# A change to a kernel

A Trainium2 kernel in raw Bass. Each change is traced through the code before it is run; then its result is given, and at the end why.

## The inputs

From the reference program:

~~~python
kernel_name = 'mk_xattn_ffn_d2_seqx_r8_9b742b'
~~~

The reference program's inputs, by name, type and shape:

~~~text
x: float32 [128, 64, 128]
ctx_1024: float32 [128, 64, 128]
mask_SxS2_ik0: int32 [64, 64]
mask_Bx1x1xS2_if1: int32 [128, 1, 1, 64]
L0_xattn_Wq: float32 [128, 128]
L0_xattn_bq: float32 [128]
L0_xattn_Wk: float32 [128, 128]
L0_xattn_bk: float32 [128]
L0_xattn_Wv: float32 [128, 128]
L0_xattn_bv: float32 [128]
L0_xattn_Wo: float32 [128, 128]
L0_xattn_bo: float32 [128]
L0_ffn_Wr: float32 [8, 128]
L0_ffn_Wqkv: float32 [8, 128, 384]
L0_ffn_Wo: float32 [8, 128, 128]
L1_xattn_sa_wq: float32 [128, 128]
L1_xattn_sa_bq: float32 [128]
L1_xattn_sa_wk: float32 [128, 128]
L1_xattn_sa_bk: float32 [128]
L1_xattn_sa_wv: float32 [128, 128]
L1_xattn_sa_bv: float32 [128]
L1_xattn_sa_wo: float32 [128, 128]
L1_xattn_sa_bo: float32 [128]
L1_xattn_ca_wq: float32 [128, 128]
L1_xattn_ca_bq: float32 [128]
L1_xattn_ca_wk: float32 [128, 128]
L1_xattn_ca_bk: float32 [128]
L1_xattn_ca_wv: float32 [128, 128]
L1_xattn_ca_bv: float32 [128]
L1_xattn_ca_wo: float32 [128, 128]
L1_xattn_ca_bo: float32 [128]
L1_xattn_ff_w1: float32 [128, 512]
L1_xattn_ff_b1: float32 [512]
L1_xattn_ff_w2: float32 [512, 128]
L1_xattn_ff_b2: float32 [128]
L1_xattn_g1: float32 [128]
L1_xattn_b1: float32 [128]
L1_xattn_g2: float32 [128]
L1_xattn_b2: float32 [128]
L1_xattn_g3: float32 [128]
L1_xattn_b3: float32 [128]
L1_ffn_router_w: float32 [16, 128]
L1_ffn_bias: float32 [16]
L1_ffn_gate_w: float32 [16, 128, 128]
L1_ffn_up_w: float32 [16, 128, 128]
L1_ffn_down_w: float32 [16, 128, 128]
L1_ffn_sh_gate_w: float32 [128, 256]
L1_ffn_sh_up_w: float32 [128, 256]
L1_ffn_sh_down_w: float32 [256, 128]
~~~

## The kernel

This version passes the check below. Parts that the changes do not touch are left out, as marked.

~~~python
from contextlib import ExitStack
import numpy as np
import concourse.bass as bass
from concourse import mybir
F32 = mybir.dt.float32
BF16 = mybir.dt.bfloat16
I32 = mybir.dt.int32
F32R = mybir.dt.float32r
ALU = mybir.AluOpType
ACT = mybir.ActivationFunctionType
AX = mybir.AxisListType
P = 128
D = 128
S = 64
BATCH = 128
# ... lines 16 to 18 left out
GB = 2 * TILES
TOK = TILES * P
NG = BATCH // GB
UNITS = 2 * TILES
HH = H // 2
# ... lines 24 to 27 left out
COLS = {}
# ... lines 29 to 52 left out
        self.a, self.at = a, at
# ... lines 54 to 73 left out
    last = len(layers) * NG - 1
# ... lines 75 to 83 left out
def attention_phase(nc, ps, C, x_res, y_res, x_in, ctx_in, key_mask, run, ahead=(), setup=None):
# ... lines 85 to 89 left out
    with ExitStack() as ctx:
        def sb(name, shape, dt=F32):
            return ctx.enter_context(nc.sbuf_tensor(f"{name}{a}", shape, dt))
        sem = ctx.enter_context(Signals(nc, f"a{a}_"))
        pk = C["pack"]
        ident, headmask = C["ident"], C["headmask"]
# ... lines 96 to 107 left out
        mx = sb("mx", [P, 2, HH])
# ... lines 109 to 133 left out
        NP = 4
# ... lines 135 to 148 left out
        prep_ready = sem("prep_ready")
        prep_copied = sem("prep_copied")
        s_ready = sem("s_ready")
        max_done = sem("max_done")
        shifted = sem("shifted")
        t_ready = sem("t_ready")
        e_ready = sem("e_ready")
# ... lines 156 to 176 left out
        passed = sem("passed")
# ... lines 178 to 222 left out
        def _(pool):
# ... lines 224 to 257 left out
            def step(g, s, first, of, before, after):
                if after:
                    inputs_of(after, g + 1, 1 - s, before)
                if not first:
                    finish(before, g - 1, 0)
                if after:
                    with_bias(after, g + 1, 1 - s, first)
                if not first:
                    finish(before, g - 1, 1)
                if not after:
                    finish(of, g, 0)
                    finish(of, g, 1)
            def prep(g, s, L):
                if L.a == 0:
                    pool.wait_ge(consts_set, 1)
                    pool.wait_ge(pack_loaded, 16)
                inputs_of(L, g, s, None)
                with_bias(L, g, s, True)
            in_layers(pool, layers, prep, step)
        @block.scalar
        def _(act):
            def norm_apply(L, g, s, two_before):
# ... lines 280 to 285 left out
                for t in range(TILES):
                    last = nc.scalar.activation(xn[:, s, t:t + 1, :], tiles_of(x_res, L.own(g), t, 1), ACT.Identity,
                                                bias=nmr[:, t:t + 1], scale=rstd[:, t:t + 1])
# ... lines 289 to 292 left out
            def spread_key(L, g, s, j):
                if j == 0:
                    act.wait_ge(prep_ready, nth(g, NP, L.nr("k")))
                last = nc.scalar.activation(kblk[:, s, :, j, :], by_batch(PREP), ACT.Identity, bias=L.bkm[:, j:j + 1],
                                            scale=headmask[:, j:j + 1])
# ... lines 298 to 327 left out
            def prep(g, s, L):
                if not L.cross:
                    norm_apply(L, g, s, None)
                for r in L.rounds:
                    if r == "xT":
                        if L.cross:
                            norm_apply(L, g, s, None)
                        copy_xT(L, g)
                    elif r == "k":
                        for j in range(HQ):
                            spread_key(L, g, s, j)
                    elif r == "q":
                        if L.a == 0:
                            copy_q(L, g, s)
                    else:
                        copy_v(L, g, s)
            def step(g, s, first, of, before, after):
                for v in range(UNITS):
                    if v > 0:
                        exps(g, v - 1)
                    elif not first:
                        exps(g - 1, UNITS - 1)
                    if v in (0, 4) and not first:
                        copy_onT(before, g - 1, v // 4)
                    if after:
                        prep_slot(after, g + 1, 1 - s, v)
                        if v == 2:
                            norm_apply(after, g + 1, 1 - s, before)
                if not after:
                    exps(g, UNITS - 1)
                    copy_onT(of, g, 0)
                    copy_onT(of, g, 1)
# ... lines 360 to 364 left out
        def _(dve):
# ... lines 366 to 455 left out
            def loaded_constants():
                dve.wait_ge(pack_loaded, 16)
                bias = COLS["a0"][0] + 5 * D
# ... lines 459 to 462 left out
            def later_constants():
                dve.wait_ge(rest_loaded, 16)
                for n in (1, 2):
                    bias = COLS[f"a{n}"][0] + 5 * D
                    nc.vector.tensor_scalar(C["bkm"][:, n, :], headmask, pk[:, bias + 1:bias + 2], None, ALU.mult
                                            ).then_inc(later_set, 1)
                nc.vector.tensor_copy(C["identb"].rearrange("p f k -> p (f k)"), C["ident4"]).then_inc(later_set, 1)
# ... lines 470 to 481 left out
            def prep(g, s, L):
                norm_stats(L, g, s)
                key_mask_of_next(L, g, s)
                copy_q(L, g, s)
# ... lines 486 to 529 left out
        def _(pe):
# ... lines 531 to 566 left out
                                nc.tensor.matmul(outs[w][64 * b:64 * b + 64, :], C["identb"][rows, hf, :],
                                                 C["qmask"][rows, hf, :].unsqueeze(1).broadcast_to((32, 2 * HQ, S)),
                                                 start=hf == 0, stop=False)
# ... lines 570 to 625 left out
            def prep(g, s, L):
                if L.a == 0:
                    pe.wait_ge(pack_loaded, 16)
                for v in range(UNITS):
                    prep_slot(L, g, s, v, True)
# ... lines 631 to 664 left out
def pipelined(eng, n, prep, step):
    prep(0, 0)
    step(0, 0, True, True)
    with eng.Fori(0, n // 2 - 1) as i:
        for s in (1, 0):
            step(i * 2 + (2 - s), s, False, True)
    step(n - 1, 1, False, False)
def two_halves(eng, n, prep, step):
    prep(0, 0)
    step(0, 0, True)
    with eng.Fori(0, n // 2 - 1) as i:
        for s in (1, 0):
            step(i * 2 + (2 - s), s, True)
    step(n - 1, 1, False)
def nth(g, n=1, k=0):
    return g * n + (k + 1)
# ... lines 681 to 684 left out
E, SH = 16, 2
K = E + SH
CH = 3
def late_phase(nc, ps, C, x_res, y_res, gate, up, down, loads, w_loaded, out):
    F = 4
    with ExitStack() as ctx:
        def sb(name, shape, dt=F32):
            return ctx.enter_context(nc.sbuf_tensor("late_" + name, shape, dt))
        sem = ctx.enter_context(Signals(nc, "late_"))
# ... lines 694 to 725 left out
        OTHERS = (5, 7, 9, 12)
        part = in_y(44, 4 * len(OTHERS)).rearrange("p (s t) d -> p s t d", t=TILES)
# ... lines 728 to 814 left out
        passed = sem("passed")
        block = ctx.enter_context(nc.Block())
        LOOPED = 4
        def relu_steps(eng, prep, step):
# ... lines 819 to 823 left out
            for g in range(LOOPED + 1, NG):
                step(g, g % 2, False, g + 1 < NG)
        def expert_steps(eng, step):
            step(0, 0, True, True)
            with eng.Fori(0, NG // 2 - 1) as i:
                for s in (1, 0):
# ... lines 830 to 837 stand in the diff
                sp.dma_start(buffer, array).then_inc(loaded, 16)
            for s in (0, 1):
                sp.sem_inc(stored[s], 1)
            with sp.Fori(0, NG // 2) as i:
# ... lines 842 to 846 left out
            for s in (0, 1):
                sp.wait_ge(stored[s], 16 * (NG // 2) + 1)
        @block.gpsimd
        def _(pool):
            def low_rows(g, s):
                pool.wait_ge(x_high, nth(g))
                pool.wait_ge(xT_copied, nth(g))
                nc.gpsimd.tensor_tensor(x_lo[:, s], xnT[:, s], x_hi[:, s], ALU.subtract).then_inc(x_split, 1)
            def split_weights(i):
                part = slice(i * CH, (i + 1) * CH)
# ... lines 857 to 860 left out
            def add_part(g, j):
# ... lines 862 to 864 left out
                nc.gpsimd.tensor_tensor(part[:, 0], part[:, 0], part[:, j], ALU.add).then_inc(part_added, 1)
            def total(g, s):
                pool.wait_ge(part_added, (g + 1) * (len(OTHERS) - 1))
                pool.wait_ge(acc_done, (g + 1) * (K - 1))
                nc.gpsimd.tensor_tensor(acc[:, s], acc[:, s], part[:, 0], ALU.add).then_inc(totals, 1)
# ... lines 870 to 872 left out
            def step(g, s, first, more):
                if more:
                    norm_power(g + 1)
                if not first:
                    total(g - 1, 1 - s)
                if more:
                    low_rows(g + 1, 1 - s)
                add_part(g, 1)
                add_part(g, 2)
                add_part(g, 3)
                if not more:
                    total(g, s)
# ... lines 885 to 887 left out
            def r_step(g, s, first, more):
# ... lines 889 to 893 left out
                nc.gpsimd.tensor_tensor(zg[:, :, :], z[:, :, :], across(C["g3"], TILES), ALU.mult).then_inc(zg_done, 1)
                pool.wait_ge(zg_done, nth(g))
                pool.sem_inc(passed, 1)
                if not first:
                    pool.wait_ge(x_done, g)
                    pool.sem_inc(passed, 1)
# ... lines 900 to 906 stand in the diff
                if type(g) is int and g == NORM_AT:
# ... lines 908 to 911 left out
        def _(act):
            def copy_xT(g, s):
                act.wait_ge(xT_ready, nth(g))
                nc.scalar.copy(x_hi[:, s], XB).then_inc(x_high, 1)
                nc.scalar.copy(xnT[:, s], XB).then_inc(xT_copied, 1)
            def route_exp(g, s):
                act.wait_ge(logits_ready, nth(g))
                nc.scalar.activation(ex[:, :], RB, ACT.Exp, scale=-1.0).then_inc(exp_done, 1)
            def high_weights(i):
                part = slice(i * CH, (i + 1) * CH)
                act.wait_ge(w_loaded[i], 48)
                nc.scalar.copy(gate_hi[:, part], gate[:, part])
                nc.scalar.copy(up_hi[:, part], up[:, part]).then_inc(w_high, 1)
            def weigh_expert(g, s, j, first):
# ... lines 926 to 933 left out
                for t in range(TILES):
                    last = nc.scalar.activation(part[:, j, t], YB[k % 2][:, t * D:(t + 1) * D], ACT.Copy,
                                                scale=comb[:, s, t, k - SH:k - SH + 1])
                last.then_inc(acc_done, 1)
            def step(g, s, first, more):
                for k in range(K):
                    act.wait_ge(g_ready, nth(g, K, k))
# ... lines 941 to 949 stand in the diff
            def copy_yT(g, s):
                act.wait_ge(yT_ready, nth(g))
                nc.scalar.copy(yT[:, s], RXB[s]).then_inc(yT_copied, 1)
# ... lines 953 to 955 left out
            def r_step(g, s, first, more):
                if more:
                    copy_rows(g + 1, 1 - s)
                for c in range(F):
# ... lines 960 to 962 left out
                    nc.scalar.activation(hT[:, c], HB[c], ACT.Relu, bias=b1[:, c:c + 1]).then_inc(relu_done, 1)
# ... lines 964 to 976 left out
        def _(pe):
            def make_xT(g, s):
                pe.wait_ge(xn_ready, nth(g))
                for t in range(TILES):
                    last = nc.tensor.transpose(XB[:, t * P:(t + 1) * P], xn[:, s, t, :], C["ident"])
                last.then_inc(xT_ready, 1)
# ... lines 983 to 988 left out
            def down_proj(g, k, first):
# ... lines 990 to 997 left out
                elif k == SH - 1:
                    if first:
                        pe.wait_ge(summed, NG)
# ... lines 1001 to 1011 left out
            def step(g, s, first, more):
                pe.wait_ge(x_split, nth(g))
                for k in range(K):
# ... lines 1015 to 1022 left out
                    if k >= 2:
# ... lines 1024 to 1032 stand in the diff
                    down_proj(g, K - 1, False)
            def r_prep(g, s):
                pe.wait_ge(yn_ready, nth(g))
                for t in range(TILES):
                    last = nc.tensor.transpose(RXB[s][:, t * P:(t + 1) * P], yn[:, s, t, :], C["ident"])
# ... lines 1038 to 1066 left out
        def _(dve):
            def add_to_x(g, s):
                dve.wait_ge(zb_done, nth(g))
                xs = tiles_of(x_res, g)
                nc.vector.tensor_tensor(xs, zb[:, s], xs, ALU.add).then_inc(x_done, 1)
            def r_step(g, s, first, more):
                if not first:
                    dve.wait_ge(z_done, g)
                dve.wait_ge(out_ready, nth(g))
# ... lines 1076 to 1081 stand in the diff
                last.then_inc(r_stats_done, 1)
                dve.wait_ge(r_stats_done, nth(g))
                dve.sem_inc(passed, 1)
# ... lines 1085 to 1094 stand in the diff
                dve.wait_ge(std_eps, nth(g))
                nc.vector.reciprocal(rs[:, :], se[:, :]).then_inc(r_rstd_done, 1)
                dve.wait_ge(r_rstd_done, nth(g))
                for t in range(TILES):
                    last = nc.vector.tensor_scalar(z[:, t, :], t1[:, t, :], r_mv[:, t, 0:1], rs[:, t:t + 1],
                                                   ALU.subtract, ALU.mult)
                last.then_inc(z_done, 1)
            V = nc.vector
            def norm_stats(g, s):
# ... lines 1104 to 1107 left out
                dve.sem_inc(passed, 1)
# ... lines 1109 to 1125 left out
            def route(g, s, parts):
# ... lines 1127 to 1183 left out
                if 5 in parts:
# ... lines 1185 to 1189 left out
                    V.tensor_reduce(nabove[:, :], t16(above), AX.X, ALU.add).then_inc(routing, 1)
# ... lines 1191 to 1193 left out
                if 6 in parts:
# ... lines 1195 to 1198 left out
                    V.scalar_tensor_tensor(tied[:, :], place[:, :], 4.0, level[:, :], ALU.is_le,
                                           ALU.mult).then_inc(routing, 1)
# ... lines 1201 to 1203 left out
                    V.tensor_tensor(w[:, :], taken[:, :], score[:, :], ALU.mult).then_inc(routing, 1)
                if 7 in parts:
                    dve.wait_ge(routing, before(g, 28))
                    V.tensor_reduce(wsum[:, :], t16(w), AX.X, ALU.add).then_inc(routing, 1)
# ... lines 1208 to 1212 left out
                    V.scalar_tensor_tensor(comb[:, s], t16(w), 2.5, winv[:, :].unsqueeze(2).broadcast_to((P, TILES, E)), ALU.mult,
                                           ALU.mult).then_inc(routing, 1)
            def product(g, k, first):
# ... lines 1216 to 1223 left out
                V.tensor_tensor(act_[:, k % 3], UB[k % 2], sg[:, k % 2], ALU.mult).then_inc(act_ready, 1)
            def accumulate(g, s, k):
# ... lines 1226 to 1237 left out
                for t in range(TILES):
                    last = V.scalar_tensor_tensor(acc[:, s, t], y[:, t], comb[:, s, t, k - SH:k - SH + 1], acc[:, s, t],
                                                  ALU.mult, ALU.add)
# ... lines 1241 to 1252 stand in the diff
                        accumulate(g, s, k - 3)
                    elif not first:
                        accumulate(g - 1, 1 - s, K - 3 + k)
# ... lines 1256 to 1266 stand in the diff
                    for k in range(K - 3, K):
                        accumulate(g, s, k)
            def r_step_and_more(g, s, first, more):
# ... lines 1270 to 1279 stand in the diff
    E, KC = 8, 8
    GT = 8
    NB = 2 * GT
    N = BATCH // NB
    ASCALE = float(D) ** -0.5
    with ExitStack() as ctx:
        def sb(name, shape, dt=F32):
            return ctx.enter_context(nc.sbuf_tensor("ch_" + name, shape, dt))
        sem = ctx.enter_context(Signals(nc, "ch_"))
# ... lines 1289 to 1304 left out
        chosen = sb("chosen", [P, 4 * S])
        count = sb("count", [P, 4 * S])
# ... lines 1307 to 1315 stand in the diff
        qkv = sb("qkv", [P, E, 3, D])
        rot1 = sb("rot1", [P, 2, 4, 2, 64])
# ... lines 1318 to 1326 stand in the diff
        prob = sb("prob", [P, 2, 4, P])
        probT = sb("probT", [P, 2, 4, P])
        avT = sb("avT", [P, 2, 4, P])
        xpT = sb("xpT", [P, NB, E, KC])
        xp = sb("xp", [P, GT, D])
        def prep_bank(n):
            return ps[:, n % 2, :]
        def bank(n):
            return ps[:, 2 + n % 6, :]
        pick_set = sem("pick_set")
        stats_done = sem("stats_done")
        moments = sem("moments")
# ... lines 1339 to 1345 stand in the diff
        choosing = sem("choosing")
        pick_ready = sem("pick_ready")
        pickw_ready = sem("pickw_ready")
        qkv_ready = sem("qkv_ready")
        qkv_copied = sem("qkv_copied")
        rotated1 = sem("rotated1")
        rotated2 = sem("rotated2")
        rotated = sem("rotated")
# ... lines 1354 to 1364 stand in the diff
        probT_copied = sem("probT_copied")
# ... lines 1366 to 1371 left out
        out_ready = sem("out_ready")
# ... lines 1373 to 1386 stand in the diff
                for n, t in enumerate(tiles4):
                    last = nc.tensor.transpose(out[0:width, n * P:(n + 1) * P], t, C["ident"])
                return last
# ... lines 1390 to 1407 stand in the diff
                pe.sem_inc(passed, 1)
                transpose4(prep_bank(3), [slot[:, r * S:(r + 1) * S] for r in range(4)], S).then_inc(prep_ready, 1)
                pe.wait_ge(prep_copied, g * NP + 3)
                pe.sem_inc(passed, 1)
                transpose4(prep_bank(4), [gatev[:, r * S:(r + 1) * S] for r in range(4)], S).then_inc(prep_ready, 1)
            def make_gathered(g, s):
                pe.wait_ge(pick_ready, nth(g))
                for n in (5, 6):
# ... lines 1416 to 1446 stand in the diff
                make_pickT(g, s)
            def make_qkv(g, s, h, first=False):
                if h == 0 and not first:
                    pe.wait_ge(av_copied, g * 2)
                for e in range(4):
                    if h == 1:
                        pe.wait_ge(qkv_copied, nth(g, 8, e))
                    nc.tensor.matmul(bank(6 * h + e)[:, 0:3 * D], xg[:, s, 4 * h + e].rearrange("p b k -> p (b k)"),
                                     wqkv[:, 4 * h + e, :], start=True, stop=True).then_inc(qkv_ready, 1)
            def make_qkT(g, s, h):
# ... lines 1457 to 1459 left out
                for n in (0, 1):
# ... lines 1461 to 1470 stand in the diff
                transpose4(bank(4 + h), [prob[:, h, e] for e in range(4)]).then_inc(probT_ready, 1)
            def make_av(g, s, h):
                pe.wait_ge(probT_copied, nth(g, 2, h))
                for e in range(4):
                    last = nc.tensor.matmul(bank(h)[:, e * P:(e + 1) * P], qkv[:, 4 * h + e, 2, :], probT[:, h, e],
                                            start=True, stop=True)
                last.then_inc(av_ready, 1)
            def make_xpT(g, s, h):
                pe.wait_ge(av_copied, nth(g, 2, h))
                for e in range(4):
                    last = nc.tensor.matmul(bank(2 + h)[:, e * P:(e + 1) * P], woe[:, 4 * h + e, :], avT[:, h, e],
                                            start=True, stop=True)
                last.then_inc(xpT_ready, 1)
            def make_xp(g, s):
                pe.wait_ge(xpT_copied, nth(g, 2, 1))
                for n in (0, 1):
                    transpose4(bank(4 + n), [xpT[:, 2 * (4 * n + t):2 * (4 * n + t) + 2].rearrange("p b e k -> p (b e k)")
                                              for t in range(4)]).then_inc(xp_ready, 1)
            def make_out(g, s):
                for n in (0, 1):
                    pe.wait_ge(xp_copied, nth(g, 2, n))
                    for t in range(4):
# ... lines 1493 to 1540 stand in the diff
                for n, dst in ((3, slotT), (4, gateT)):
                    act.wait_ge(prep_ready, nth(g, NP, n))
                    for bb in (0, 1):
                        last = A.copy(dst[64 * bb:64 * bb + 64, :, :],
                                      prep_bank(n)[0:S, :].rearrange("p (t b e) -> p t b e", b=2, e=32)[:, :, bb, 0:E])
                    last.then_inc(prep_copied, 1)
            def by_expert(dst, n):
                return dst.rearrange("p e b k -> p b e k")[:, 8 * n:8 * n + 8]
            def prep_gathered(g, s):
                for n in (5, 6):
                    act.wait_ge(prep_ready, nth(g, NP, n))
                    A.copy(by_expert(xg[:, s], n - 5), prep_bank(n).rearrange("p (b e k) -> p b e k", e=E, k=KC)
# ... lines 1553 to 1571 stand in the diff
                prep_pickT(g, s)
            def copy_qkv(g, h):
                for e in range(4):
                    act.wait_ge(qkv_ready, nth(g, 8, 4 * h + e))
                    last = A.copy(qkv[:, 4 * h + e].rearrange("p c n -> p (c n)"), bank(6 * h + e)[:, 0:3 * D])
                    last.then_inc(qkv_copied, 1)
            def copy_qkT(g, h):
                act.wait_ge(qkT_ready, nth(g, 2, h))
                A.copy(qT[:, h], bank(4 + 6 * h))
# ... lines 1581 to 1587 stand in the diff
            def copy_xpT(g, h):
                act.wait_ge(xpT_ready, nth(g, 2, h))
                A.copy(xpT[:, :, :, :].rearrange("p b e k -> p e b k")[:, 4 * h:4 * h + 4],
                       bank(2 + h).rearrange("p (e b k) -> p e b k", e=4, k=KC)).then_inc(xpT_copied, 1)
            def copy_results(g):
                for h in (0, 1):
# ... lines 1594 to 1632 stand in the diff
                dve.wait_ge(stats_done, g + 1)
                dve.sem_inc(passed, 1)
                for t in range(GT):
                    last = V.bn_aggr(mv[:, t, :], stats[:, t, :])
                last.then_inc(moments, 1)
# ... lines 1638 to 1644 stand in the diff
                last.then_inc(xn_ready, 1)
            def choose(g, s, part):
                by_r = lambda t: t[:, :].rearrange("p (r k) -> p r k", k=S)
                wide = lambda t: t.unsqueeze(2).broadcast_to((P, 4, S))
                if part == 0:
                    dve.wait_ge(prep_copied, nth(g, NP, 2))
# ... lines 1651 to 1654 left out
                    dve.sem_inc(passed, 1)
# ... lines 1656 to 1658 left out
                if part == 1:
                    dve.wait_ge(choosing, nth(g, NC, 2))
                    V.tensor_tensor(by_r(gt), by_r(gatev), wide(m8[:, :, 7]), ALU.is_gt).then_inc(choosing, 1)
                    dve.wait_ge(choosing, nth(g, NC, 3))
                    V.tensor_tensor(by_r(eq), by_r(gatev), wide(m8[:, :, 7]), ALU.is_equal).then_inc(choosing, 1)
                    dve.wait_ge(choosing, nth(g, NC, 4))
                    V.tensor_reduce(ngt[:, :], by_r(gt), AX.X, ALU.add).then_inc(choosing, 1)
                if part == 2:
                    dve.wait_ge(choosing, nth(g, NC, 5))
                    V.tensor_tensor_scan(ceq[:, :], C["resetmask"], eq[:, :], 0.0, ALU.mult, ALU.add).then_inc(choosing, 1)
                    dve.wait_ge(choosing, nth(g, NC, 6))
                    V.tensor_tensor(by_r(tot), by_r(ceq), wide(ngt[:, :]), ALU.add).then_inc(choosing, 1)
                    dve.wait_ge(choosing, nth(g, NC, 7))
                    V.scalar_tensor_tensor(tied[:, :], tot[:, :], float(KC), eq[:, :], ALU.is_le, ALU.mult).then_inc(choosing, 1)
                if part == 3:
# ... lines 1674 to 1676 left out
                    V.tensor_tensor_scan(count[:, :], C["resetmask"], chosen[:, :], 0.0, ALU.mult, ALU.add).then_inc(choosing, 1)
                    dve.wait_ge(choosing, nth(g, NC, 10))
                    V.tensor_tensor(slot[:, :], count[:, :], chosen[:, :], ALU.mult).then_inc(choosing, 1)
# ... lines 1680 to 1698 stand in the diff
            def rotate(g, s, h):
                dve.wait_ge(qkv_copied, nth(g, 8, 4 * h + 3))
                es = slice(4 * h, 4 * h + 4)
                cos2 = trig[:, s, es, 0:64].unsqueeze(2).broadcast_to((P, 4, 2, 64))
                sins = [trig[:, s, es, 64 + 32 * j:96 + 32 * j].unsqueeze(2).broadcast_to((P, 4, 2, 32)) for j in (0, 1)]
                V.tensor_tensor(rot1[:, h], qkv[:, es, 0:2, 0:64], cos2, ALU.mult).then_inc(rotated1, 1)
                V.tensor_tensor(rot2[:, h, :, :, 0:32], qkv[:, es, 0:2, 32:64], sins[0], ALU.mult)
                V.tensor_tensor(rot2[:, h, :, :, 32:64], qkv[:, es, 0:2, 0:32], sins[1], ALU.mult).then_inc(rotated2, 1)
                dve.wait_ge(rotated1, nth(g, 2, h))
                dve.wait_ge(rotated2, nth(g, 2, h))
# ... lines 1709 to 1725 stand in the diff
                                ).then_inc(prob_ready, 1)
            def add_out(g):
                for n in (0, 1):
                    dve.wait_ge(out_ready, nth(g, 2, n))
# ... lines 1730 to 1762 stand in the diff
            return ctx.enter_context(nc.sbuf_tensor(name, shape, dt))
        ps = ctx.enter_context(nc.psum_tensor("ps", [P, 8, 512], F32))
        pack = sb("pack", [P, PACK])
        x_res = sb("x_res", [P, NG * TILES, D])
        C = {"pack": pack}
        for n, (at, w) in COLS.items():
            C[n] = pack[:, at:at + w]
        C["identb"] = sb("identb", [P, 2, S], BF16)[:, :, :]
# ... lines 1771 to 1794 left out
def kernel(**inputs):
# ... lines 1796 to 1799 left out
    def put(name, v, off=0):
        v = np.asarray(v, np.float32)
        v = v.reshape(v.shape[0], -1)
        at = COLS[name][0] + off
# ... lines 1804 to 1852 left out
~~~

## The check

Each version is built for the chip and then run in the instruction-level simulator with its race detector on. The run must end, and the outputs must be finite and agree with the reference within bounds. A version can fail by a data race, a semaphore race, a deadlock, NaN or inf, wrong values, a read of memory that it has not written, or a refusal by the build. The simulator fills memory that was never written with NaN and refuses most reads of bytes that still belong to an earlier tile.

## Change 1, to the kernel above

~~~diff
--- before.py
+++ after.py
@@ -830,8 +830,7 @@
                     step(i * 2 + (2 - s), s, False, True)
             step(NG - 1, 1, False, False)
         SPLIT_AT = LOOPED + 1
-        NORM_AT, TURN_AT, LOGITS_AT = 9, 10, 11
-        ROUTE_AT = {12: (0, 1, 2), 13: (3, 4, 5), 14: (6, 7)}
+        NORM_AT, APPLY_AT, TURN_AT, LOGITS_AT = 7, 9, 12, 13
         @block.sync
         def _(sp):
             for buffer, array, loaded in loads:
@@ -900,7 +899,7 @@
                 nc.gpsimd.tensor_tensor(zb[:, s], zg[:, :, :], across(C["b3"], TILES), ALU.add).then_inc(zb_done, 1)
             def r_step_and_more(g, s, first, more):
                 r_step(g, s, first, more)
-                if type(g) is int and g == TURN_AT:
+                if type(g) is int and g == LOGITS_AT:
                     low_rows(0, 0)
                 if type(g) is int and SPLIT_AT <= g < SPLIT_AT + K // CH:
                     split_weights(g - SPLIT_AT)
@@ -941,9 +940,9 @@
                     nc.scalar.activation(sg[:, k % 2], GB_[k % 2], ACT.Silu).then_inc(silu_done, 1)
                     if k - 3 in OTHERS:
                         weigh_expert(g, s, OTHERS.index(k - 3), first)
-                    if more and k == 3:
+                    if more and k == (6 if first else 3):
                         copy_xT(g + 1, 1 - s)
-                    if more and k == 5:
+                    if more and k == (8 if first else 5):
                         route_exp(g + 1, 1 - s)
             def copy_rows(g, s):
                 nc.scalar.copy(yn[:, s], tiles_of(y_res, g)).then_inc(yn_ready, 1)
@@ -1024,9 +1023,9 @@
                         down_proj(g, k - 2, first)
                     elif not first:
                         down_proj(g - 1, K - 2 + k, False)
-                    if more and k == 3:
+                    if more and k == (6 if first else 3):
                         make_xT(g + 1, 1 - s)
-                    if more and k == 5:
+                    if more and k == (8 if first else 5):
                         logits(g + 1, 1 - s)
                 if not more:
                     down_proj(g, K - 2, False)
@@ -1076,6 +1075,12 @@
                 dve.wait_ge(yb_ready, nth(g))
                 nc.vector.tensor_tensor(t1[:, :, :], OUTB[s].rearrange("p (t d) -> p t d", d=D), yb[:, s], ALU.add
                                         ).then_inc(summed, 1)
+                if more:
+                    row_moments(g)
+                    if not first:
+                        add_to_x(g - 1, 1 - s)
+                    scale_rows(g)
+            def row_moments(g):
                 dve.wait_ge(summed, nth(g))
                 for t in range(TILES):
                     last = nc.vector.bn_stats(r_st[:, t, :], t1[:, t, :])
@@ -1085,10 +1090,6 @@
                 for t in range(TILES):
                     last = nc.vector.bn_aggr(r_mv[:, t, :], r_st[:, t, :])
                 last.then_inc(r_moments, 1)
-                if not first and more:
-                    add_to_x(g - 1, 1 - s)
-                if more:
-                    scale_rows(g)
             def scale_rows(g):
                 dve.wait_ge(std_done, nth(g))
                 nc.vector.tensor_scalar(se[:, :], sd[:, :], EPS, None, ALU.add).then_inc(std_eps, 1)
@@ -1241,12 +1242,16 @@
                 last.then_inc(acc_done, 1)
             def first_group(k):
                 if k == 0:
-                    scale_rows(NG - 1)
+                    row_moments(NG - 1)
+                if k < 4:
+                    route(0, 0, ((2,), (3, 4), (5, 6), (7,))[k])
                 if k == 1:
                     add_to_x(NG - 2, 0)
-                if k == 4:
+                    scale_rows(NG - 1)
+                if k == 8:
                     add_to_x(NG - 1, 1)
             ROUTE_SLOTS = (6, 7, 8, 9, 10, 11, 14, 16)
+            FIRST_SLOTS = (9, 10, 11, 12, 13, 14, 15, 16)
             def step(g, s, first, more):
                 for k in range(K):
                     if k >= 3:
@@ -1256,11 +1261,11 @@
                     product(g, k, first)
                     if first:
                         first_group(k)
-                    if more and k == (2 if first else 0):
+                    if more and k == (4 if first else 0):
                         norm_stats(g + 1, 1 - s)
-                    if more and k == (3 if first else 2):
+                    if more and k == (5 if first else 2):
                         norm_apply(g + 1, 1 - s)
-                    for part, at in enumerate(ROUTE_SLOTS):
+                    for part, at in enumerate(FIRST_SLOTS if first else ROUTE_SLOTS):
                         if more and k == at:
                             route(g + 1, 1 - s, [part])
                 if not more:
@@ -1270,10 +1275,10 @@
                 r_step(g, s, first, more)
                 if type(g) is int and g == NORM_AT:
                     norm_stats(0, 0)
-                if type(g) is int and g == TURN_AT:
+                if type(g) is int and g == APPLY_AT:
                     norm_apply(0, 0)
-                if type(g) is int and g in ROUTE_AT:
-                    route(0, 0, ROUTE_AT[g])
+                if type(g) is int and g == LOGITS_AT + 1:
+                    route(0, 0, (0, 1))
             relu_steps(dve, lambda g, s: None, r_step_and_more)
             expert_steps(dve, step)
 def choice_phase(nc, ps, C, x_res, wqkv, woe, w_loaded):
@@ -1307,9 +1312,8 @@
         slot = sb("slot", [P, 4 * S])
         slotT = sb("slotT", [P, GT, E])
         gateT = sb("gateT", [P, GT, E])
-        pick = sb("pick", [P, GT, 2, E * KC])
+        pick = sb("pick", [P, E, GT, 2, KC])
         pickw = sb("pickw", [P, GT, 2, E * KC])
-        trigT = sb("trigT", [P, E, NB, KC])
         xg = sb("xg", [P, 2, E, NB, KC])
         trig = sb("trig", [P, 2, E, P])
         pickT = sb("pickT", [P, 2, GT, P])
@@ -1318,9 +1322,10 @@
         rot2 = sb("rot2", [P, 2, 4, 2, 64])
         qT = sb("qT", [P, 2, 4 * P])
         kT = sb("kT", [P, 2, 4 * P])
-        sm = sb("sm", [P, 2, 4, P])
         mx = sb("mx", [P, 2, 4])
-        dif = sb("dif", [P, 2, 4, P])
+        nmx = sb("nmx", [P, 2, 4])
+        identb = sb("identb", [P, P], BF16)
+        negb = sb("negb", [P, P], BF16)
         pe_ = sb("pe", [P, 2, 4, P])
         sums = sb("sums", [P, 2, 4])
         inv = sb("inv", [P, 2, 4])
@@ -1339,7 +1344,7 @@
         var_eps = sem("var_eps")
         rstd_done = sem("rstd_done")
         xn_ready = sem("xn_ready")
-        NP = 13
+        NP = 11
         prep_ready = sem("prep_ready")
         prep_copied = sem("prep_copied")
         NC = 12
@@ -1354,11 +1359,10 @@
         qkT_ready = sem("qkT_ready")
         qkT_copied = sem("qkT_copied")
         s_ready = sem("s_ready")
-        s_masked = sem("s_masked")
+        mask_set = sem("mask_set")
         max_done = sem("max_done")
         shifted = sem("shifted")
         e_ready = sem("e_ready")
-        sum_done = sem("sum_done")
         inv_done = sem("inv_done")
         prob_ready = sem("prob_ready")
         probT_ready = sem("probT_ready")
@@ -1373,14 +1377,40 @@
         out_added = sem("out_added")
         def tiles(g, k=0, n=GT):
             return x_res[:, bass.ds(g * GT + k, n), :]
+        def in_steps(eng, front, prep, step):
+            front(0)
+            prep(0, 0)
+            front(1)
+            step(0, 0, True, True, True)
+            with eng.Fori(0, N // 2 - 2) as i:
+                for s in (1, 0):
+                    step(i * 2 + (2 - s), s, False, True, True)
+            for g in range(N - 3, N):
+                step(g, g % 2, False, g + 1 < N, g + 2 < N)
         passed = sem("passed")
         block = ctx.enter_context(nc.Block())
         @block.gpsimd
         def _(pool):
-            def prep(g, s):
+            def front(g):
                 pool.wait_ge(var_eps, nth(g))
                 nc.gpsimd.tensor_tensor(rstd[:, :], veps[:, :], C["mhalf"][:, :], ALU.pow).then_inc(rstd_done, 1)
-            two_halves(pool, N, prep, lambda g, s, more: prep(g + 1, 1 - s) if more else None)
+            def prep(g, s):
+                pool.wait_ge(pick_ready, nth(g))
+                for b in (0, 1):
+                    r = slice(64 * b, 64 * b + 64)
+                    last = nc.gpsimd.tensor_tensor(
+                        pickw[r, :, b, :].rearrange("p t (e k) -> p t e k", k=KC),
+                        pick[r, :, :, b, :].rearrange("p e t k -> p t e k"),
+                        gateT[r].unsqueeze(3).broadcast_to((64, GT, E, KC)), ALU.mult)
+                last.then_inc(pickw_ready, 1)
+                pool.wait_ge(pickw_ready, nth(g))
+                pool.sem_inc(passed, 1)
+            def step(g, s, first, more, more_rows):
+                if more:
+                    prep(g + 1, 1 - s)
+                if more_rows:
+                    front(g + 2)
+            in_steps(pool, front, prep, step)
         @block.tensor
         def _(pe):
             def transpose4(out, tiles4, width=P):
@@ -1390,18 +1420,23 @@
             def round_(g, n):
                 if n >= 2:
                     pe.wait_ge(prep_copied, nth(g, NP, n - 2))
-            def make_xT(g, s):
+            def make_xT(g):
                 pe.wait_ge(xn_ready, nth(g))
-                pe.wait_ge(prep_copied, g * NP)
+                if type(g) is not int or g > 0:
+                    pe.wait_ge(prep_copied, g * NP)
+                    pe.sem_inc(passed, 1)
                 for n in (0, 1):
                     transpose4(prep_bank(n), [xn[:, 4 * n + t, :] for t in range(4)]).then_inc(prep_ready, 1)
-            def make_logits(g, s):
+            def make_logits(g):
                 pe.wait_ge(prep_copied, nth(g, NP, 1))
                 for q in range(4):
                     last = nc.tensor.matmul(prep_bank(2)[32 * q:32 * q + 32, 0:4 * S], C["wr"],
                                             xnT[:, :].rearrange("p (r q k) -> p q r k", q=4, k=S)[:, q],
                                             start=True, stop=True)
                 last.then_inc(prep_ready, 1)
+            def front(g):
+                make_xT(g)
+                make_logits(g)
             def make_token_rows(g, s):
                 pe.wait_ge(choosing, (g + 1) * NC)
                 pe.wait_ge(prep_copied, g * NP + 2)
@@ -1416,31 +1451,25 @@
                     round_(g, n)
                     for t in range(4):
                         last = nc.tensor.matmul(prep_bank(n)[:, t * P:(t + 1) * P], xn[:, 4 * (n - 5) + t, :],
-                                                pick[:, 4 * (n - 5) + t].rearrange("p b n -> p (b n)"),
+                                                pick[:, :, 4 * (n - 5) + t].rearrange("p e b k -> p b e k"),
                                                 start=True, stop=True)
                     last.then_inc(prep_ready, 1)
             def make_trig(g, s):
                 for n in (7, 8):
                     round_(g, n)
                     for t in range(4):
-                        last = nc.tensor.matmul(prep_bank(n)[:, t * P:(t + 1) * P], C["trig"],
-                                                pick[:, 4 * (n - 7) + t].rearrange("p b n -> p (b n)"),
-                                                start=True, stop=True)
+                        e = 4 * (n - 7) + t
+                        last = nc.tensor.matmul(prep_bank(n)[:, t * P:(t + 1) * P],
+                                                pick[:, e].rearrange("p t b k -> p (t b k)"),
+                                                C["trig"], start=True, stop=True)
                     last.then_inc(prep_ready, 1)
-                for n in (9, 10):
-                    pe.wait_ge(prep_copied, nth(g, NP, 8))
-                    round_(g, n)
-                    transpose4(prep_bank(n), [trigT[:, 4 * (n - 9) + e].rearrange("p b k -> p (b k)") for e in range(4)]
-                               ).then_inc(prep_ready, 1)
             def make_pickT(g, s):
                 pe.wait_ge(pickw_ready, nth(g))
-                for n in (11, 12):
+                for n in (9, 10):
                     round_(g, n)
-                    transpose4(prep_bank(n), [pickw[:, 4 * (n - 11) + t].rearrange("p b n -> p (b n)") for t in range(4)]
+                    transpose4(prep_bank(n), [pickw[:, 4 * (n - 9) + t].rearrange("p b n -> p (b n)") for t in range(4)]
                                ).then_inc(prep_ready, 1)
             def prep(g, s):
-                make_xT(g, s)
-                make_logits(g, s)
                 make_token_rows(g, s)
                 make_gathered(g, s)
                 make_trig(g, s)
@@ -1461,10 +1490,12 @@
                     last = transpose4(bank(4 + 6 * h + n), [qkv[:, 4 * h + e, n, :] for e in range(4)])
                 last.then_inc(qkT_ready, 1)
             def make_scores(g, s, h):
+                nc.tensor.matmul(bank(12 + h), identb[:, :], negb[:, :].unsqueeze(1).broadcast_to((P, 4, P)),
+                                 start=True, stop=False)
                 pe.wait_ge(qkT_copied, nth(g, 2, h))
                 for e in range(4):
                     cols = slice(e * P, (e + 1) * P)
-                    last = nc.tensor.matmul(bank(12 + h)[:, cols], qT[:, h, cols], kT[:, h, cols], start=True, stop=True)
+                    last = nc.tensor.matmul(bank(12 + h)[:, cols], qT[:, h, cols], kT[:, h, cols], start=False, stop=e == 3)
                 last.then_inc(s_ready, 1)
             def make_probT(g, s, h):
                 pe.wait_ge(prob_ready, nth(g, 2, h))
@@ -1493,48 +1524,52 @@
                         last = nc.tensor.matmul(bank(2 + n)[:, t * D:(t + 1) * D], pickT[:, s, 4 * n + t], xp[:, 4 * n + t],
                                                 start=True, stop=True)
                     last.then_inc(out_ready, 1)
-            def make_results(g, s):
-                make_xpT(g, s, 0)
-                make_xpT(g, s, 1)
-                make_xp(g, s)
-                make_out(g, s)
-            def step(g, s, first, more):
+            def step(g, s, first, more, more_rows):
                 make_qkv(g, s, 0, first)
-                if more:
-                    make_xT(g + 1, 1 - s)
                 make_qkv(g, s, 1)
                 make_qkT(g, s, 0)
-                if more:
-                    make_logits(g + 1, 1 - s)
+                if not first:
+                    pe.wait_ge(qkv_copied, nth(g, 8, 7))
+                    make_xpT(g - 1, 1 - s, 0)
+                    make_xpT(g - 1, 1 - s, 1)
                 make_qkT(g, s, 1)
                 make_scores(g, s, 0)
                 make_scores(g, s, 1)
                 if not first:
-                    make_results(g - 1, 1 - s)
+                    make_xp(g - 1, 1 - s)
+                if more:
+                    make_token_rows(g + 1, 1 - s)
+                if not first:
+                    make_out(g - 1, 1 - s)
                 make_probT(g, s, 0)
                 make_probT(g, s, 1)
+                if more:
+                    make_gathered(g + 1, 1 - s)
                 make_av(g, s, 0)
                 make_av(g, s, 1)
                 if more:
-                    make_token_rows(g + 1, 1 - s)
-                    make_gathered(g + 1, 1 - s)
                     make_trig(g + 1, 1 - s)
                     make_pickT(g + 1, 1 - s)
-                else:
+                if more_rows:
+                    front(g + 2)
+                if not more:
                     pe.wait_ge(out_added, g * 2)
-                    make_results(g, s)
+                    make_xpT(g, s, 0)
+                    make_xpT(g, s, 1)
+                    make_xp(g, s)
+                    make_out(g, s)
             pe.wait_ge(w_loaded, 32)
-            pipelined(pe, N, prep, step)
+            pe.wait_ge(mask_set, 1)
+            in_steps(pe, front, prep, step)
         @block.scalar
         def _(act):
             A = nc.scalar
             def copy_round(g, n, out, rows=P):
                 act.wait_ge(prep_ready, nth(g, NP, n))
                 return A.copy(out, prep_bank(n)[0:rows, :])
-            def prep_front(g, s):
+            def front(g):
                 for n in (0, 1):
                     copy_round(g, n, xnT[:, n * 512:(n + 1) * 512]).then_inc(prep_copied, 1)
-            def prep_exp(g, s):
                 act.wait_ge(prep_ready, nth(g, NP, 2))
                 A.activation(ex[:, :], prep_bank(2)[:, 0:4 * S], ACT.Exp, scale=-1.0).then_inc(prep_copied, 1)
             def prep_token_rows(g, s):
@@ -1553,19 +1588,13 @@
                            ).then_inc(prep_copied, 1)
             def prep_trig(g, s):
                 for n in (7, 8):
-                    act.wait_ge(prep_ready, nth(g, NP, n))
-                    A.copy(by_expert(trigT[:, :, :, :], n - 7), prep_bank(n).rearrange("p (b e k) -> p b e k", e=E, k=KC)
-                           ).then_inc(prep_copied, 1)
-                for n in (9, 10):
-                    copy_round(g, n, trig[:, s, 4 * (n - 9):4 * (n - 9) + 4].rearrange("p e n -> p (e n)")
+                    copy_round(g, n, trig[:, s, 4 * (n - 7):4 * (n - 7) + 4].rearrange("p e n -> p (e n)")
                                ).then_inc(prep_copied, 1)
             def prep_pickT(g, s):
-                for n in (11, 12):
-                    copy_round(g, n, pickT[:, s, 4 * (n - 11):4 * (n - 11) + 4].rearrange("p t n -> p (t n)")
+                for n in (9, 10):
+                    copy_round(g, n, pickT[:, s, 4 * (n - 9):4 * (n - 9) + 4].rearrange("p t n -> p (t n)")
                                ).then_inc(prep_copied, 1)
             def prep(g, s):
-                prep_front(g, s)
-                prep_exp(g, s)
                 prep_token_rows(g, s)
                 prep_gathered(g, s)
                 prep_trig(g, s)
@@ -1581,7 +1610,10 @@
                 A.copy(kT[:, h], bank(5 + 6 * h)).then_inc(qkT_copied, 1)
             def exps(g, h):
                 act.wait_ge(shifted, nth(g, 2, h))
-                A.activation(pe_[:, h], dif[:, h], ACT.Exp, scale=ASCALE).then_inc(e_ready, 1)
+                for e in range(4):
+                    last = A.activation(pe_[:, h, e], bank(12 + h)[:, e * P:(e + 1) * P], ACT.Exp, bias=nmx[:, h, e:e + 1],
+                                        scale=ASCALE, accum_out=sums[:, h, e:e + 1])
+                last.then_inc(e_ready, 1)
             def copy4(g, h, ready, out, n, copied):
                 act.wait_ge(ready, nth(g, 2, h))
                 A.copy(out.rearrange("p e n -> p (e n)"), bank(n)).then_inc(copied, 1)
@@ -1594,39 +1626,39 @@
                     copy_xpT(g, h)
                 for n in (0, 1):
                     copy4(g, n, xp_ready, xp[:, 4 * n:4 * n + 4], 4 + n, xp_copied)
-            def step(g, s, first, more):
+            def step(g, s, first, more, more_rows):
                 copy_qkv(g, 0)
-                if more:
-                    prep_front(g + 1, 1 - s)
                 copy_qkv(g, 1)
                 copy_qkT(g, 0)
-                if more:
-                    prep_exp(g + 1, 1 - s)
-                copy_qkT(g, 1)
                 if not first:
                     for h in (0, 1):
                         copy_xpT(g - 1, h)
+                copy_qkT(g, 1)
                 exps(g, 0)
                 if not first:
                     for n in (0, 1):
                         copy4(g - 1, n, xp_ready, xp[:, 4 * n:4 * n + 4], 4 + n, xp_copied)
+                if more:
+                    prep_token_rows(g + 1, 1 - s)
                 exps(g, 1)
                 for h in (0, 1):
                     copy4(g, h, probT_ready, probT[:, h], 4 + h, probT_copied)
+                if more:
+                    prep_gathered(g + 1, 1 - s)
                 for h in (0, 1):
                     copy4(g, h, av_ready, avT[:, h], h, av_copied)
                 if more:
-                    prep_token_rows(g + 1, 1 - s)
-                    prep_gathered(g + 1, 1 - s)
                     prep_trig(g + 1, 1 - s)
                     prep_pickT(g + 1, 1 - s)
-                else:
+                if more_rows:
+                    front(g + 2)
+                if not more:
                     copy_results(g)
-            pipelined(act, N, prep, step)
+            in_steps(act, front, prep, step)
         @block.vector
         def _(dve):
             V = nc.vector
-            def norm(g, s):
+            def norm(g):
                 for t in range(GT):
                     last = V.bn_stats(stats[:, t, :], tiles(g, t, 1))
                 last.then_inc(stats_done, 1)
@@ -1638,7 +1670,8 @@
                 dve.wait_ge(moments, nth(g))
                 V.tensor_scalar(veps[:, :], mv[:, :, 1], EPS, None, ALU.add).then_inc(var_eps, 1)
                 dve.wait_ge(rstd_done, nth(g))
-                dve.wait_ge(prep_ready, g * NP)
+                if type(g) is not int or g > 0:
+                    dve.wait_ge(prep_ready, g * NP - 4)
                 for t in range(GT):
                     last = V.tensor_scalar(xn[:, t:t + 1, :], tiles(g, t, 1), mv[:, t, 0:1], rstd[:, t:t + 1],
                                            ALU.subtract, ALU.mult)
@@ -1680,19 +1713,13 @@
             def make_pick(g, s):
                 dve.wait_ge(prep_copied, nth(g, NP, 4))
                 iota = C["kiota"].rearrange("p (e k) -> p e k", k=KC).unsqueeze(1).broadcast_to((P, GT, E, KC))
-                view = lambda t, b, r: t[r, :, b, :].rearrange("p t (e k) -> p t e k", k=KC)
+                picked = lambda b, r: pick[r, :, :, b, :].rearrange("p e t k -> p t e k")
                 wide = lambda t, r: t[r].unsqueeze(3).broadcast_to((64, GT, E, KC))
                 for b in (0, 1):
                     r = slice(64 * b, 64 * b + 64)
-                    last = V.tensor_tensor(view(pick, b, r), wide(slotT, r), iota[r], ALU.is_equal)
+                    last = V.tensor_tensor(picked(b, r), wide(slotT, r), iota[r], ALU.is_equal)
                 last.then_inc(pick_ready, 1)
-                dve.wait_ge(pick_ready, nth(g))
-                for b in (0, 1):
-                    r = slice(64 * b, 64 * b + 64)
-                    last = V.tensor_tensor(view(pickw, b, r), view(pick, b, r), wide(gateT, r), ALU.mult)
-                last.then_inc(pickw_ready, 1)
             def prep(g, s):
-                norm(g, s)
                 for part in range(4):
                     choose(g, s, part)
                 make_pick(g, s)
@@ -1709,17 +1736,12 @@
                 V.tensor_tensor(qkv[:, es, 0:2, 0:64], rot1[:, h], rot2[:, h], ALU.add).then_inc(rotated, 1)
             def shift(g, h):
                 dve.wait_ge(s_ready, nth(g, 2, h))
-                V.tensor_tensor(sm[:, h], bank(12 + h).rearrange("p (e n) -> p e n", n=P),
-                                C["negmask"].unsqueeze(1).broadcast_to((P, 4, P)), ALU.add).then_inc(s_masked, 1)
-                dve.wait_ge(s_masked, nth(g, 2, h))
-                V.tensor_reduce(mx[:, h], sm[:, h], AX.X, ALU.max).then_inc(max_done, 1)
+                V.tensor_reduce(mx[:, h], bank(12 + h).rearrange("p (e n) -> p e n", n=P), AX.X, ALU.max
+                                ).then_inc(max_done, 1)
                 dve.wait_ge(max_done, nth(g, 2, h))
-                V.tensor_tensor(dif[:, h], sm[:, h], mx[:, h].unsqueeze(2).broadcast_to((P, 4, P)), ALU.subtract
-                                ).then_inc(shifted, 1)
+                V.tensor_scalar(nmx[:, h], mx[:, h], -ASCALE, None, ALU.mult).then_inc(shifted, 1)
             def normalise(g, h):
                 dve.wait_ge(e_ready, nth(g, 2, h))
-                V.tensor_reduce(sums[:, h], pe_[:, h], AX.X, ALU.add).then_inc(sum_done, 1)
-                dve.wait_ge(sum_done, nth(g, 2, h))
                 V.reciprocal(inv[:, h], sums[:, h]).then_inc(inv_done, 1)
                 dve.wait_ge(inv_done, nth(g, 2, h))
                 V.tensor_tensor(prob[:, h], pe_[:, h], inv[:, h].unsqueeze(2).broadcast_to((P, 4, P)), ALU.mult
@@ -1730,33 +1752,36 @@
                     xs = tiles(g, 4 * n, 4)
                     V.tensor_tensor(xs, bank(2 + n).rearrange("p (t d) -> p t d", d=D), xs, ALU.add
                                     ).then_inc(out_added, 1)
-            def step(g, s, first, more):
+            def step(g, s, first, more, more_rows):
                 if more:
-                    norm(g + 1, 1 - s)
-                dve.wait_ge(prep_copied, nth(g, NP, 10))
+                    choose(g + 1, 1 - s, 0)
+                dve.wait_ge(prep_copied, nth(g, NP, 8))
                 rotate(g, s, 0)
+                if more:
+                    choose(g + 1, 1 - s, 1)
                 rotate(g, s, 1)
                 if more:
-                    choose(g + 1, 1 - s, 0)
+                    choose(g + 1, 1 - s, 2)
                 shift(g, 0)
                 if more:
-                    choose(g + 1, 1 - s, 1)
+                    choose(g + 1, 1 - s, 3)
                 shift(g, 1)
+                if more:
+                    make_pick(g + 1, 1 - s)
                 normalise(g, 0)
                 normalise(g, 1)
-                if more:
-                    choose(g + 1, 1 - s, 2)
-                    choose(g + 1, 1 - s, 3)
                 if not first:
                     add_out(g - 1)
-                if more:
-                    make_pick(g + 1, 1 - s)
-                else:
+                if more_rows:
+                    norm(g + 2)
+                if not more:
                     add_out(g)
-            V.memset(pick[:, :, :, :], 0.0)
+            V.memset(pick[:, :, :, :, :], 0.0)
+            V.tensor_copy(identb[:, :], C["ident"])
+            V.tensor_copy(negb[:, :], C["negmask"]).then_inc(mask_set, 1)
             V.memset(pickw[:, :, :, :], 0.0).then_inc(pick_set, 1)
             dve.wait_ge(pick_set, 1)
-            pipelined(dve, N, prep, step)
+            in_steps(dve, norm, prep, step)
 def build(nc, x_in, ctx_in, q_mask, key_mask, pack_in, wqkv_in, woe_in, gate_in, up_in, down_in, out):
     with ExitStack() as ctx:
         def sb(name, shape, dt=F32):
~~~

### Trace

1. The hunks in order.
 - Late constants: NORM_AT 7, APPLY_AT 9, TURN_AT 12, LOGITS_AT 13; ROUTE_AT goes.
 - Pool: `low_rows(0, 0)` moves to LOGITS_AT.
 - Act and PE: for `first`, xT moves to k=6 and logits/exp to k=8.
 - DVE: `row_moments` is split out of `r_step`. `first_group` runs it for NG-1, with route parts 2 to 7, `scale_rows` at k=1 and `add_to_x(NG-1)` at k=8. FIRST_SLOTS is 9..16.
 - Choice buffers: `pick` becomes [P,E,GT,2,KC]; `trigT`, `sm`, `dif` go; `nmx`, `identb`, `negb` come. NP is 11. `s_masked` and `sum_done` go; `mask_set` comes.
 - `in_steps` with `front`, `prep` and `step(…, more_rows)`. Pool computes `pickw`.
 - PE: trig is made directly, mask matmul inside scores, and the step is reordered.
 - Act: exp reads PSUM with bias and accum_out; reordered.
 - DVE: `norm` waits `g * NP - 4`; shift and normalise shortened; reordered; new setup copies.

2. Late phase, NG = 128/8 = 16. The last relu step, g=15, ends at `summed` on DVE. `product(0, 0)` then comes before `row_moments(15)`. Could that block? The PE's `wait_ge(summed, NG)` is met in `r_step(15)`. Who fills `std_done` is in left-out lines, so nothing is concluded there. Pool's `wait_ge(x_done, 15)` is met by `add_to_x(14)` at k=1, whose zb came from pool step 14 after `scale_rows(14)`. `scale_rows(15)` rewrites `z` after that `zb_done` wait, so z is free.

3. Is `comb` ready? At k=3 `accumulate(0,s,0)` precedes route part 7, but experts 0 and 1 are shared (SH=2). The first `comb` column is used for expert 2, at k=5. Route(0) ends at k=3. For group 1: stats at k=4, apply at 5, xT at 6, logits at 8, parts from 9. Each producer precedes its consumer. `low_rows(0,0)` at 13 follows the xT turn at 12. Where `xn` lies is left out.

4. Choice phase, N = 128/16 = 8. `in_steps` runs step 0, then Fori(0,2) gives g=1..4, then 5, 6, 7 with s=1,0,1. `more_rows` is false for g=6 and 7. Fronts run 0, 1, then 2..7. All covered.

5. Rounds per group: 0,1 xT; 2 logits; 3,4 token rows; 5,6 gathered; 7,8 trig; 9,10 pickT. That is 11 = NP. Round 0 waits g*11. `norm(1)` waits `prep_ready` ≥ 7, which is rounds 0..6, the last readers of `xn`. `norm(7)` waits 73 = 66+7. Both hold.

6. New pool work: `pick` and `gateT` are read after `pick_ready`, itself after `prep_copied(g,4)`. `pickw` is rewritten for g+1 only after prep_copied reached (g+1)*11+5, past pickT(g). `gateT` is rewritten after PE waited `pickw_ready(g)`. Operands are SBUF, three free dims, start partitions 0 and 64. The zero fill is ordered by `pick_set`. Legal and ordered.

7. Trig layout: lhsT `pick[:, e]` has M = 8·2·8 = 128 in order (t b k), matching `xg`'s (b k) with b = 2t+b. Gathered columns are p b e k per t, matching the act view. The values keep their meaning.

8. The mask matmul writes bank(12+h), PSUM banks 2 and 3, before `wait_ge(qkT_copied…)`. Does act still read qkv there? For g>0 PE has waited `qkv_copied, nth(g,8,7)`. For g=0 nearby waits in `make_qkT` are left out, though the qkT operands come from `rotate`, which waits that copy. start=True covers all 512 columns and later matmuls add, as the Trainium skill's PSUM page describes. `identb` and `negb` precede `mask_set`. Exp reads PSUM after `shifted`, so DVE's max read is over.

9. Waiting cycles in a middle trip, g=2. DVE make_pick(3) needs act token rows(3), after exps(2,0) and the xp(1) copies; PE makes token rows(3) after scores(2,1). exps(2,1) needs shift(2,1), before make_pick. norm(4) needs gathered(3), which PE issues after probT, whose `prob_ready` came earlier on DVE. No cycle.

10. PSUM reuse of offsets 2 and 3 (banks 4, 5): qkv h=0 with e=2,3, then xpT, then out. `make_out(g-1)` fills them and DVE `add_out(g-1)` reads them. The next writer is `make_qkv(g+1, …, 0)`, e=2,3. It waits only `pe.wait_ge(av_copied, g * 2)`, which guards offsets 0 and 1. What stands for the DVE read?

11. For g=1..5: DVE runs `add_out(g - 1)` then `norm(g + 2)`; PE's `front(g+2)` waits `xn_ready` before `make_qkv(g+1)`. So the read is ordered. Step 0 has no add_out.

12. For g=6, `more_rows` is false. DVE: make_pick(7), normalise(6,0), normalise(6,1), `add_out(5)`. PE: out(5), probT(6), gathered(7), av(6), trig(7), pickT(7), then make_qkv(7,0). PE's waits are `prob_ready` for 6, `pick_ready` for 7, `pickw_ready` for 7, prep_copied and `av_copied` ≥ 14. Every DVE increment behind these precedes `add_out(5)`. The pool and act chains also hang on `pick_ready(7)` and `prob_ready(6)`. `out_added` is waited (≥14) only at the end of PE step 7, after make_qkv(7,0).

13. Did the old order have this? There `add_out(g - 1)` preceded `make_pick(g + 1)`, and PE waited `pick_ready` before the next qkv. That edge goes with the reorder; `xn_ready` replaces it only while `more_rows` holds. So PE's qkv(7) write of e=2,3 to banks 4 and 5 is unordered with DVE's read of out(5). The Trainium skill's PSUM page makes any two engines on one bank and quadrant a collision unless guarded by a semaphore.

14. Forecast: step 12 gives an unordered pair in every run, though in time DVE would usually be done first. A detector that follows semaphores should report it; values would most likely be right otherwise. Hidden late-phase lines are a lesser risk. Had it passed, the riskiest access would be this same pair.

Verdict before the run: it fails with a data race (chance of passing: 12 in 100).

### Result

The version failed with a data race.

~~~text
PsumBankConflict: PSUM bank conflict (core 0): PE WRITE(ps) and the earlier DVE READ(ps) both use PSUM bank 4, partitions 0-31, and nothing orders them: the earlier instruction is DVE instruction #993 and engine PE is only synchronized with DVE instructions through #992.
Prior Instruction I-4284 : DVE TensorTensor wait:S[ch_out_ready]>=11 out=[dt.float32@x_res_set+5120:[[8192, 128], [1, 512]]] in=[dt.float32@ps_set+2048:[[4096, 128], [1, 512]], dt.float32@x_res_set+5120:[[8192, 128], [1, 512]]] op=AluOpType.add  update:S[ch_out_added]++1
Current Instruction I-2791 :  PE Matmult out=[dt.float32@ps_set+2048:[[4096, 128], [1, 384]]] in=[dt.float32@wqkv_set+768:[[3072, 128], [1, 384]], dt.float32@ch_xg_set+1280:[[2048, 128], [1, 128]]] start_tensor_calc=True stop_tensor_calc=True tile_size=(128, 128) tile_position=(0, 0)  update:S[ch_qkv_ready]++1
~~~

## Trying a fix

Step 12 found this. DVE #993, waiting `ch_out_ready` >= 11, is `add_out(5)`, n=0; PE's write, at `wqkv` offset 768 (expert 2), is `make_qkv(7, …, 0)` on bank 4. The repair must make PE wait `out_added` >= 12, where `more` is false.

~~~diff
--- before.py
+++ after.py
@@ -1526,4 +1526,6 @@
                     last.then_inc(out_ready, 1)
             def step(g, s, first, more, more_rows):
+                if not more:
+                    pe.wait_ge(out_added, (g - 1) * 2)
                 make_qkv(g, s, 0, first)
                 make_qkv(g, s, 1)
~~~

At g=7 the wait asks for 12, the count after both adds of `add_out(5)`, so the writes of banks 4 and 5 follow both reads. Those adds need only `out(5)` and the normalising of group 6, already issued by PE, so no cycle arises. The later increments follow `make_out(6)`, after the wait. Groups 1 to 6 keep the `xn_ready` edge. The main remaining risk is a second fault in the late phase, whose lines are partly left out. Chance of passing: 83 in 100.

The patched version passed the check.

The run confirms that this order meets the check; the patched version was not run on a chip. The wait cures the fault and keeps the change, but experts 0 and 1, on other banks, now wait too. "The repair must" is too strong: `add_out(g - 1)` before `make_pick` would also mend it, through `pick_ready`. "Already issued by PE" fits `make_out(5)` alone: `normalise` runs on DVE. No hunk was tested alone.

## Why change 1 failed

The deciding rule is on the Trainium skill's PSUM page: accesses by two engines to one bank and quadrant must be kept apart, and a semaphore is what orders them. Before the change, DVE ran `add_out(g - 1)` ahead of `make_pick(g + 1, 1 - s)`. PE waited for that `pick_ready` before its next qkv, so the reads were protected in the tail steps as well.

The chip does not arbitrate: an overlap would raise an error, and the colliding read would mostly return wrong data (not run on a chip).

The trace in hindsight. The forecast was right. Steps 12 and 13 decided it, and both hold. The list in step 10 leaves out `make_qkv` with h=1, which also writes offsets 2 and 3 before xpT; its `qkv_copied` waits come after the h=0 writes, so the open question stays the same. The list of waits in step 12 leaves out `xp_copied` and `probT_copied`; act signals both, and neither depends on `add_out(5)`, so its conclusion stands. Steps 2, 3 and 8 leaned in part on left-out lines (`std_done`, the place of `xn`, `make_qkT`); the pass of the patched version settles these only for the simulator. The result settles the doubt of step 14 whether the detector reports the pair.

To carry over. When a pipelined step is reordered, list for each PSUM bank the last access by one engine and the signal that orders the next access by another, and test that signal in the tail steps too, where a flag such as `more_rows` may remove it.
